# A change to a kernel

A Trainium2 kernel in Tile. Each change is traced through the code before it is run; then its result is given, and at the end why.

## The inputs

The reference program's inputs, by name, type and shape:

~~~text
x: float32 [2, 96, 128, 128]
L0_conv_in_w: float32 [4, 384, 96]
L0_conv_conv_w: float32 [4, 192, 4]
L0_conv_conv_b: float32 [4, 192]
L0_conv_xproj_w: float32 [4, 38, 192]
L0_conv_dt_w: float32 [4, 192, 6]
L0_conv_dt_b: float32 [4, 192]
L0_conv_A_log: float32 [4, 192, 16]
L0_conv_Dp: float32 [4, 192]
L0_conv_outp_w: float32 [4, 96, 192]
L0_conv_fuse_w: float32 [96, 384]
L0_conv_fuse_b: float32 [96]
L0_ffn_W1: float32 [384, 96]
L0_ffn_b1: float32 [384]
L0_ffn_W2: float32 [96, 384]
L0_ffn_b2: float32 [96]
L1_conv_kernel: float32 [96, 96, 3, 3]
L1_ffn_W1: float32 [384, 96]
L1_ffn_b1: float32 [384]
L1_ffn_W2: float32 [96, 384]
L1_ffn_b2: float32 [96]
~~~

## The kernel

This version passes the check below.

~~~python
from contextlib import ExitStack
import numpy as np
import concourse.bass as bass
import concourse.tile as tile
from concourse import mybir
from concourse._compat import with_exitstack
F32 = mybir.dt.float32
F16 = mybir.dt.float16
BF16 = mybir.dt.bfloat16
F8 = mybir.dt.float8e5
AF = mybir.ActivationFunctionType
ALU = mybir.AluOpType
PSUM = bass.MemoryType.PSUM
DRAM = bass.MemoryType.DRAM
NB = 2
C = 96
W = 128
L = W * W
T = 512
NT = L // T
R = T // W
S = 16
RK = 6
DI = 192
HID = 384
PAIRS = ((0, 2), (1, 3))
NG = 3
AHEAD = 3
DTO = 96
@with_exitstack
def tile_metaformer(ctx: ExitStack, tc: tile.TileContext, a: dict, out: bass.AP):
    nc = tc.nc
    cpool = ctx.enter_context(tc.tile_pool(name="const", bufs=1))
    accp = ctx.enter_context(tc.tile_pool(name="accp", bufs=1))
    dpool = ctx.enter_context(tc.tile_pool(name="dram", bufs=2, space=DRAM))
    def const(name, shape):
        t = cpool.tile(list(shape), F32, name=name)
        nc.sync.dma_start(t, a[name])
        return t
    mean_w = cpool.tile([C, C], F32, name="mean_w")
    nc.vector.memset(mean_w, 1.0 / C)
    eps_c = cpool.tile([128, 1], F32, name="eps_c")
    nc.vector.memset(eps_c, 1e-6)
    eps_t = cpool.tile([128, 1], F32, name="eps_t")
    nc.vector.memset(eps_t, 1e-5)
    bcast_w = const("bcast_w", (128, R, C))
    ident = const("ident", (128, 128))
    inz = const("inz", (C, 4, DI))
    convb = const("convb", (128, 2, NG))
    bdw = const("bdw", (128, 2, NG, DTO + 2 * RK))
    cw = const("cw", (128, 2, NG, 2 * S))
    dtw = const("dtw", (2 * RK, 2, NG * 128))
    dtb = const("dtb", (128, 2, NG))
    dskip = const("dskip", (128, 2, NG))
    fuseb = const("fuseb", (C, 1))
    amat = cpool.tile([128, 2, NG, S], F32, name="amat")
    sel = cpool.tile([96, S, 2, 128], BF16, name="sel")
    gmat = cpool.tile([128, 2, NG + 1, C], F32, name="gmat")
    inx = cpool.tile([C, 4, 4, DI], F32, name="inx")
    nc.vector.memset(gmat, 0.0)
    with tc.tile_pool(name="prep", bufs=1) as pp, tc.tile_pool(name="prep_ps", bufs=2, space=PSUM) as pps:
        alog = pp.tile([128, 2, NG, S], F32, name="alog")
        nc.sync.dma_start(alog, a["alog"])
        nc.scalar.activation(alog, alog, AF.Exp)
        nc.vector.tensor_scalar_mul(amat, alog, -1.0)
        onehot = pp.tile([96, 2, S], F32, name="onehot")
        nc.sync.dma_start(onehot, a["onehot"])
        for d in range(2):
            nc.vector.tensor_copy(sel[:, :, d, :], onehot[:, d, :, None].broadcast_to((96, S, 128)))
        inxw = pp.tile([C, 4, DI], F32, name="inxw")
        nc.sync.dma_start(inxw, a["inx"])
        taps = pp.tile([C, 4, 4, DI], F32, name="taps")
        nc.sync.dma_start(taps, a["taps"].broadcast_to((C, 4, 4, DI)))
        for d in range(4):
            nc.vector.tensor_tensor(inx[:, d], taps[:, d], inxw[:, d, None, :].broadcast_to((C, 4, DI)), ALU.mult)
        outw = pp.tile([C, 4, DI], F32, name="outw")
        nc.sync.dma_start(outw, a["outw"])
        fusew = pp.tile([C, 4, C], F32, name="fusew")
        nc.sync.dma_start(fusew, a["fusew"])
        for pi, (da, db) in enumerate(PAIRS):
            pieces = [
                (slice(0, 128), da, 0, 128),
                (slice(0, 64), da, 128, 192),
                (slice(64, 128), db, 0, 64),
                (slice(0, 128), db, 64, 192),
            ]
            for g, (rows, d, lo, hi) in enumerate(pieces):
                ps = pps.tile([128, C], F32, name="ps")
                nc.tensor.matmul(ps[rows, :], outw[:, d, lo:hi], fusew[:, d, :], start=True, stop=True)
                nc.vector.tensor_copy(gmat[rows, pi, g, :], ps[rows, :])
    def layernorm(x, eps, dst, wp, psp, **cast):
        pm = psp.tile([C, T], F32, name="pm", tag="pln", bufs=3)
        nc.tensor.matmul(pm, mean_w, x, start=True, stop=True)
        xm = wp.tile([C, T], F32, name="xm")
        nc.vector.tensor_tensor(xm, x, pm, ALU.subtract)
        sq = wp.tile([C, T], F32, name="sq")
        nc.scalar.activation(sq, xm, AF.Square)
        pv = psp.tile([128, W], F32, name="pv", bufs=1)
        for q in range(R):
            nc.tensor.matmul(
                pv[32 * q : 32 * q + 32, :], mean_w[:, 0:32], sq[:, q * W : (q + 1) * W], start=True, stop=True
            )
        sd = wp.tile([128, W], F32, name="sd")
        nc.scalar.activation(sd, pv, AF.Sqrt, bias=eps)
        nc.vector.reciprocal(sd, sd)
        pr = psp.tile([C, T], F32, name="pr", tag="pln", bufs=3)
        for q in range(R):
            nc.tensor.matmul(pr[:, q * W : (q + 1) * W], bcast_w[:, q, :], sd, start=True, stop=True)
        if len(dst.shape) == 3:
            xm, pr = (v.rearrange("c (h w) -> c h w", w=W) for v in (xm, pr))
        nc.vector.tensor_tensor(dst, xm, pr, ALU.mult, **cast)
    def normalize(b, acc, xnr, xnc):
        blk = 4 * T
        with tc.tile_pool(name="n1", bufs=1) as full, tc.tile_pool(name="n2", bufs=2) as wp, tc.tile_pool(
            name="n_ps", bufs=2, space=PSUM
        ) as psp:
            xn = full.tile([C, L], F32, name="xn")
            for j in range(L // blk):
                sl = bass.ts(j, blk)
                nc.sync.dma_start(acc[:, sl], a["x"][b, :, sl])
            for j in range(L // blk):
                for i in range(4):
                    sl = bass.ds(j * blk + i * T, T)
                    layernorm(acc[:, sl], eps_c[:, 0:1], xn[:, sl], wp, psp)
                sl = bass.ts(j, blk)
                nc.sync.dma_start(xnr[:, sl], xn[:, sl])
            cols = xn.rearrange("c (h w) -> c w h", w=W)
            for j in range(L // blk):
                st = wp.tile([C, blk], F32, name="st")
                half = blk // W // 2
                for i, eng in enumerate((nc.gpsimd.tensor_copy, nc.scalar.copy)):
                    eng(
                        st[:, i * half * W : (i + 1) * half * W].rearrange("c (w h) -> c w h", h=W),
                        cols[:, j * 2 * half + i * half : j * 2 * half + (i + 1) * half, :],
                    )
                nc.sync.dma_start(xnc[:, bass.ts(j, blk)], st)
    def mamba(acc, xnr, xnc):
        with ExitStack() as st:
            pool = lambda n, bufs, **kw: st.enter_context(tc.tile_pool(name=n, bufs=bufs, **kw))
            io, one, two, gen = pool("io", 2), pool("one", 1), pool("two", 2), pool("gen", 6)
            ps_bc, ps_y, ps_m = (pool(n, k, space=PSUM) for n, k in (("ps_bc", 2), ("ps_y", 1), ("ps_m", 3)))
            rows_d = pool("rows_d", 3, space=DRAM)
            hst = one.tile([128, NG, S], F32, name="hst")
            acc_w = acc.rearrange("c (h w) -> c w h", w=W)
            def misc():
                return ps_m.tile([128, T], F32, name="misc")
            def inproj(pi, g, w, src, taps):
                ps = misc()
                for k in taps:
                    se = {"start": k == taps[0], "stop": k == taps[-1]}
                    for d, rows, lo, hi in (
                        ((0, slice(0, 128), 0, 128),),
                        ((0, slice(0, 64), 128, 192), (1, slice(64, 128), 0, 64)),
                        ((1, slice(0, 128), 64, 192),),
                    )[g]:
                        nc.tensor.matmul(ps[rows, :], w(PAIRS[pi][d], k, lo, hi), src[d][:, k : k + T], **se)
                return ps
            def prologue(pi, i, d):
                rev = pi == 1
                lo = L - (i + 1) * T if rev else i * T
                src = []
                for n, dram in (("xa", xnr), ("xb", xnc)):
                    t = io.tile([C, T + 3], F32, name=n)
                    if i == 0:
                        nc.gpsimd.memset(t[:, T : T + 3] if rev else t[:, 0:3], 0.0)
                        nc.sync.dma_start(t[:, 0:T] if rev else t[:, 3 : T + 3], dram[:, lo : lo + T])
                    else:
                        nc.sync.dma_start(t, dram[:, lo : lo + T + 3] if rev else dram[:, lo - 3 : lo + T])
                    src.append(t[:, ::-1] if rev else t)
                yield
                d["xc"], d["sz"], d["dt"], d["dtu"] = [], [], [], []
                ps = []
                for g in range(NG):
                    ps.append(inproj(pi, g, lambda dd, k, lo, hi: inx[:, dd, k, lo:hi], src, (0, 1, 2, 3)))
                    yield
                for g in range(NG):
                    xc = gen.tile([128, T], F32, name="xc")
                    nc.scalar.activation(xc, ps[g], AF.Silu, bias=convb[:, pi, g : g + 1])
                    d["xc"].append(xc)
                for g in range(NG):
                    z = inproj(pi, g, lambda dd, k, lo, hi: inz[:, dd, lo:hi], src, (3,))
                    sz = gen.tile([128, T], F32, name="sz", bufs=5)
                    nc.scalar.activation(sz, z, AF.Silu)
                    d["sz"].append(sz)
                nc.scalar.preload_act_table_set("natural_log_exp_and_others")
                yield
                ps = misc()
                for g in range(NG):
                    nc.tensor.matmul(ps[0 : 2 * S, :], cw[:, pi, g, :], d["xc"][g], start=g == 0, stop=g == NG - 1)
                crow = one.tile([2 * S, T], F32, name="crow")
                nc.scalar.copy(crow, ps[0 : 2 * S, :])
                d["cd"] = rows_d.tile([2 * S, T], F32, name="cd")
                nc.sync.dma_start(d["cd"], crow)
                yield
                ps = misc()
                for g in range(NG):
                    nc.tensor.matmul(ps[0 : DTO + 2 * RK, :], bdw[:, pi, g, :], d["xc"][g], start=g == 0, stop=g == NG - 1)
                parts = two.tile([96, T], BF16, name="parts")
                nc.scalar.copy(parts, ps[0:96, :])
                rest = one.tile([96, T], F32, name="rest")
                nc.vector.tensor_tensor(rest, ps[0:96, :], parts, ALU.subtract)
                dtr = one.tile([2 * RK, T], F32, name="dtr")
                nc.scalar.copy(dtr, ps[DTO : DTO + 2 * RK, :])
                yield
                mid = one.tile([96, T], BF16, name="mid")
                nc.gpsimd.tensor_copy(mid, rest)
                nc.vector.tensor_copy(parts[32:64, :], mid[32:64, :])
                nc.gpsimd.tensor_tensor(parts[64:96, :], rest[64:96, :], mid[64:96, :], ALU.subtract)
                d["parts"] = parts
                yield
                for g in range(NG):
                    ps = misc()
                    nc.tensor.matmul(ps, dtw[:, pi, g * 128 : (g + 1) * 128], dtr, start=True, stop=True)
                    bias = dtb[:, pi, g : g + 1]
                    e = one.tile([128, T], F32, name="e")
                    nc.scalar.activation(e, ps, AF.Abs, bias=bias)
                    dt = gen.tile([128, T], F32, name="dt", bufs=4)
                    nc.scalar.activation(dt, ps, AF.Relu, bias=bias)
                    nc.scalar.activation(e, e, AF.Exp, scale=-1.0)
                    yield
                    q = one.tile([128, T], F32, name="q")
                    nc.vector.tensor_scalar(q, e, 1.0, 1.0, ALU.add, ALU.subtract)
                    ln = one.tile([128, T], F32, name="ln")
                    nc.scalar.activation(ln, e, AF.Ln, bias=1.0)
                    nc.gpsimd.tensor_tensor(q, e, q, ALU.subtract)
                    nc.gpsimd.tensor_tensor(ln, ln, q, ALU.add)
                    nc.gpsimd.tensor_tensor(dt, dt, ln, ALU.add)
                    dtu = gen.tile([128, T], F32, name="dtu", bufs=4)
                    nc.gpsimd.tensor_tensor(dtu, dt, d["xc"][g], ALU.mult)
                    d["dt"].append(dt)
                    d["dtu"].append(dtu)
                    yield
            def c_rows(d, g, s):
                cs = gen.tile([128, 2, T], F32, name="cs", bufs=4)
                for half in range(2) if g == 1 else (slice(None),):
                    rows = slice(half * 64, half * 64 + 64) if g == 1 else half
                    at = s + S * (half if g == 1 else g // 2)
                    n = 64 if g == 1 else 128
                    nc.sync.dma_start(cs[rows], d["cd"][None, at : at + 2, :].broadcast_to((n, 2, T)))
                return cs
            def inputs_of(pi, d, g, s):
                bp = ps_bc.tile([128, 2, T], F32, name="bc")
                for j in range(2):
                    w = sel[:, s + j, :, :].rearrange("k d m -> k (d m)")[:, 64 * g : 64 * g + 128]
                    nc.tensor.matmul(bp[:, j, :], w, d["parts"], start=True, stop=True)
                da = two.tile([128, 2, T], F32, name="da")
                for j in range(2):
                    nc.scalar.activation(da[:, j, :], d["dt"][g], AF.Exp, scale=amat[:, pi, g, s + j : s + j + 1])
                return bp, da
            def scans(i, d, g, s, y, cs, bp, da):
                nc.vector.tensor_tensor(bp, d["dtu"][g][:, None, :].broadcast_to((128, 2, T)), bp, ALU.mult)
                h = two.tile([128, 2, T], F32, name="h")
                for j in range(2):
                    nc.vector.tensor_tensor_scan(
                        h[:, j, :], da[:, j, :], bp[:, j, :],
                        0.0 if i == 0 else hst[:, g, s + j : s + j + 1], ALU.mult, ALU.add,
                    )
                nc.scalar.copy(hst[:, g, s : s + 2], h[:, :, T - 1])
                hc = two.tile([128, 2, T], F32, name="hc")
                nc.gpsimd.tensor_tensor(hc, h, cs, ALU.mult)
                for j in range(2):
                    nc.tensor.matmul(y, ident, hc[:, j, :], start=s + j == 0, stop=s + j == S - 1)
            def finish(pi, i, d, g, y):
                rev = pi == 1
                lo = L - (i + 1) * T if rev else i * T
                t = one.tile([128, T], F32, name=f"yg{g}")
                nc.vector.scalar_tensor_tensor(t, d["xc"][g], dskip[:, pi, g : g + 1], y, ALU.mult, ALU.add)
                nc.gpsimd.tensor_tensor(t, t, d["sz"][g], ALU.mult)
                d["yg"].append(t[:, ::-1] if rev else t)
                yg = d["yg"]
                if g == 1:
                    po = misc()[0:C, :]
                    nc.tensor.matmul(po, gmat[:, pi, 0, :], yg[0], start=True, stop=False)
                    nc.tensor.matmul(po, gmat[:, pi, 1, :], yg[1], start=False, stop=True)
                    dst = acc[:, lo : lo + T]
                    if pi == 0:
                        nc.vector.scalar_tensor_tensor(dst, po, fuseb[:, 0:1], dst, ALU.add, ALU.add)
                    else:
                        nc.vector.tensor_tensor(dst, dst, po, ALU.add)
                elif g == 2:
                    po = misc()[0:C, :]
                    nc.tensor.matmul(po, gmat[:, pi, 2, :], yg[1], start=True, stop=False)
                    nc.tensor.matmul(po, gmat[:, pi, 3, :], yg[2], start=False, stop=True)
                    dst = acc_w[:, lo // W : lo // W + R, :]
                    nc.vector.tensor_tensor(dst, dst, po.rearrange("c (w h) -> c w h", h=W), ALU.add)
            st.enter_context(tc.manual_schedule(engines={mybir.EngineType.Activation}))
            steps = [(pi, i) for pi in range(2) for i in range(NT)]
            units = [(g, s) for g in range(NG) for s in range(0, S, 2)]
            nu = len(units)
            state = [{"yg": []} for _ in steps] + [{}] * 2
            for _ in prologue(*steps[0], state[0]):
                pass
            cs = {k: c_rows(state[0], *units[k]) for k in range(AHEAD)}
            got = inputs_of(steps[0][0], state[0], *units[0])
            for n, (pi, i) in enumerate(steps):
                last = n + 1 == len(steps)
                d, nxt = state[n], state[n + 1]
                ahead = iter(()) if last else prologue(*steps[n + 1], nxt)
                for u, (g, s) in enumerate(units):
                    if s == 0:
                        y = ps_y.tile([128, T], F32, name="y")
                    k = u + AHEAD
                    if k < nu or not last:
                        cs[k] = c_rows(state[n + k // nu], *units[k % nu])
                    if u + 1 < nu:
                        coming = inputs_of(pi, d, *units[u + 1])
                    else:
                        for _ in ahead:
                            pass
                        coming = None if last else inputs_of(steps[n + 1][0], nxt, *units[0])
                    scans(i, d, g, s, y, cs[u], *got)
                    got = coming
                    if s == S - 2:
                        finish(pi, i, d, g, y)
                    if u >= 2:
                        next(ahead, None)
                cs = {k - nu: v for k, v in cs.items() if k >= nu}
    def ffn_and_conv(b, acc):
        with ExitStack() as st:
            pool = lambda n, bufs, **kw: st.enter_context(tc.tile_pool(name=n, bufs=bufs, **kw))
            one, wp = pool("f1", 1), pool("f2", 3)
            psp = pool("f_ps", 2, space=PSUM)
            kw = one.tile([C, 9, C], F32, name="kw")
            nc.sync.dma_start(kw, a["kw"])
            layers = []
            for n in range(2):
                w1f = one.tile([C, HID], F32, name=f"w1f{n}")
                nc.sync.dma_start(w1f, a[f"w1_{n}"])
                w1 = one.tile([C, HID], F8, name=f"w1{n}")
                nc.vector.tensor_copy(w1, w1f, saturate=False)
                w2f = one.tile([128, 3, C], F32, name=f"w2f{n}")
                nc.sync.dma_start(w2f, a[f"w2_{n}"])
                w2 = one.tile([128, 3, C], F8, name=f"w2{n}")
                nc.vector.tensor_copy(w2, w2f, saturate=False)
                bs = []
                for name, rows, cols in ((f"b1_{n}", 128, 3), (f"b2_{n}", C, 1)):
                    bf = one.tile([rows, cols], F32, name=f"f{name}")
                    nc.sync.dma_start(bf, a[name])
                    b8 = one.tile([rows, cols], F8, name=f"q{name}")
                    nc.vector.tensor_copy(b8, bf, saturate=False)
                    bq = one.tile([rows, cols], F32, name=name)
                    nc.vector.tensor_copy(bq, b8)
                    bs.append(bq)
                layers.append((w1, w2, *bs))
            pad = one.tile([C, W + 2, W + 2], F32, name="pad")
            for edge in (pad[:, 0, :], pad[:, W + 1, :], pad[:, :, 0], pad[:, :, W + 1]):
                nc.gpsimd.memset(edge, 0.0)
            def ffn(n, r):
                w1, w2, b1, b2 = layers[n]
                x = acc[:, r * T : (r + 1) * T]
                xq = wp.tile([C, T], F8, name="xq")
                layernorm(x, eps_t[:, 0:1], xq, wp, psp, saturate=False)
                hq = wp.tile([128, 3, T], F8, name="hq")
                for m in range(3):
                    ph = psp.tile([128, T], F32, name="ph")
                    nc.tensor.matmul(ph, w1[:, m * 128 : (m + 1) * 128], xq, start=True, stop=True)
                    h16 = wp.tile([128, T], F16, name="h16")
                    nc.scalar.copy(h16, ph)
                    nc.vector.tensor_scalar(h16, h16, b1[:, m : m + 1], 0.0, ALU.add, ALU.max)
                    nc.vector.tensor_copy(hq[:, m, :], h16, saturate=False)
                po = psp.tile([C, T], F32, name="po")
                for m in range(3):
                    nc.tensor.matmul(po, w2[:, m, :], hq[:, m, :], start=m == 0, stop=m == 2)
                y16 = wp.tile([C, T], F16, name="y16")
                nc.scalar.copy(y16, po)
                nc.vector.tensor_scalar(y16, y16, b2[:, 0:1], None, ALU.add)
                nc.gpsimd.tensor_tensor(x, x, y16, ALU.add)
            for r in range(NT + 1):
                if r < NT:
                    ffn(0, r)
                    layernorm(
                        acc[:, r * T : (r + 1) * T], eps_c[:, 0:1],
                        pad[:, 1 + r * R : 1 + (r + 1) * R, 1 : 1 + W], wp, psp,
                    )
                if r > 0:
                    sl = slice((r - 1) * T, r * T)
                    pc = psp.tile([C, T], F32, name="pc", tag="po")
                    for t in range(9):
                        ky, kx = t // 3, t % 3
                        rows = pad[:, (r - 1) * R + ky : r * R + ky, kx : kx + W]
                        nc.tensor.matmul(pc, kw[:, t, :], rows, start=t == 0, stop=t == 8)
                    nc.vector.tensor_tensor(acc[:, sl], acc[:, sl], pc, ALU.add)
                    ffn(1, r - 1)
                    nc.sync.dma_start(out[b, :, sl], acc[:, sl])
    for b in range(NB):
        acc = accp.tile([C, L], F32, name="acc")
        xnr = dpool.tile([C, L], F32, name="xnr")
        xnc = dpool.tile([C, L], F32, name="xnc")
        normalize(b, acc, xnr, xnc)
        mamba(acc, xnr, xnc)
        ffn_and_conv(b, acc)
def _layout(v):
    f = np.float32
    order = [d for pair in PAIRS for d in pair]
    rows = lambda w: w[order].reshape(2, NG, 128, -1).transpose(2, 0, 1, 3)
    xw = v["L0_conv_xproj_w"]
    bdw = np.zeros((2, 2 * DI, DTO + 2 * RK), f)
    cw = np.zeros((2, 2 * DI, 2 * S), f)
    dtw = np.zeros((2 * RK, 2, 2 * DI), f)
    for pi, pair in enumerate(PAIRS):
        for k, d in enumerate(pair):
            at = slice(k * DI, (k + 1) * DI)
            for copy in range(3):
                to = slice(copy * 32 + k * S, copy * 32 + (k + 1) * S)
                bdw[pi, at, to] = xw[d, RK : RK + S].T
            cw[pi, at, k * S : (k + 1) * S] = xw[d, RK + S :].T
            bdw[pi, at, DTO + k * RK : DTO + (k + 1) * RK] = xw[d, :RK].T
            dtw[k * RK : (k + 1) * RK, pi, at] = v["L0_conv_dt_w"][d].T
    grouped = lambda w: w.reshape(2, NG, 128, -1).transpose(2, 0, 1, 3)
    bcast = np.zeros((128, R, C), f)
    for q in range(R):
        bcast[32 * q, q, :] = 1.0
    out = {
        "x": v["x"].reshape(NB, C, L),
        "bcast_w": bcast,
        "ident": np.eye(128, dtype=f),
        "onehot": np.tile(np.eye(2 * S, dtype=f), (3, 1)).reshape(96, 2, S),
        "inx": v["L0_conv_in_w"][:, :DI].transpose(2, 0, 1),
        "inz": v["L0_conv_in_w"][:, DI:].transpose(2, 0, 1),
        "taps": v["L0_conv_conv_w"].transpose(0, 2, 1)[None],
        "convb": rows(v["L0_conv_conv_b"])[..., 0],
        "bdw": grouped(bdw),
        "cw": grouped(cw),
        "dtw": dtw,
        "dtb": rows(v["L0_conv_dt_b"])[..., 0],
        "alog": rows(v["L0_conv_A_log"]),
        "dskip": rows(v["L0_conv_Dp"])[..., 0],
        "outw": v["L0_conv_outp_w"].transpose(1, 0, 2),
        "fusew": v["L0_conv_fuse_w"].reshape(C, 4, C).transpose(2, 1, 0),
        "fuseb": v["L0_conv_fuse_b"].reshape(C, 1),
        "kw": v["L1_conv_kernel"].transpose(1, 2, 3, 0).reshape(C, 9, C),
    }
    for n in range(2):
        p = f"L{n}_ffn_"
        out[f"w1_{n}"] = v[p + "W1"].T
        out[f"b1_{n}"] = v[p + "b1"].reshape(3, 128).T
        out[f"w2_{n}"] = v[p + "W2"].T.reshape(3, 128, C).transpose(1, 0, 2)
        out[f"b2_{n}"] = v[p + "b2"].reshape(C, 1)
    return {k: np.ascontiguousarray(w) for k, w in out.items()}
def kernel(**inputs):
    import concourse.bacc as bacc
    from concourse.bass_utils import run_bass_kernel_spmd as run
    nc = bacc.Bacc("TRN2", target_bir_lowering=False, num_devices=1)
    arrays, args = {}, {}
    for name, w in _layout({k: np.asarray(w) for k, w in inputs.items()}).items():
        arrays[f"in_{name}_dram"] = w
        args[name] = nc.dram_tensor(f"in_{name}_dram", w.shape, mybir.dt.from_np(w.dtype), kind="ExternalInput").ap()
    out = nc.dram_tensor("out_0_dram", (NB, C, L), F32, kind="ExternalOutput").ap()
    with tile.TileContext(nc) as tc:
        tile_metaformer(tc, args, out)
    r = run(nc, [arrays], core_ids=[0])
    return r.results[0]["out_0_dram"].reshape(NB, C, W, W)
~~~

## The check

Each version is built for the chip and then run in the instruction-level simulator with its race detector on. The run must end, and the outputs must be finite and agree with the reference within bounds. A version can fail by a data race, a semaphore race, a deadlock, NaN or inf, wrong values, a read of memory that it has not written, or a refusal by the build. The simulator fills memory that was never written with NaN and refuses most reads of bytes that still belong to an earlier tile. Tile gives a tile its slot at its first write; tiles of one tag take their slots in the order in which the code first writes them, while other ready work may be reordered; a deadlock over slots is found when the kernel is built. The race detector takes semaphore waits and drains, with what follows from them, as order. Queue order serves between TensorE's matmuls and transposes, except in the row-tile case below; on another engine it does not order a compute instruction's write after an earlier compute instruction's read, whatever the distance. It also counts as data races, when nothing orders them, two engines on one PSUM bank and 32-partition quadrant, reads included; two matmuls from different row tiles of one tiling mode into one bank and quadrant; and two Pool instructions in which different Q7 cores both read or both write the same 16 partitions, the cores being counted from each operand's start partition. A wait on an engine's compute instruction covers its earlier compute instructions. Most reads of SBUF or PSUM bytes last written under another tensor's name are refused, padding included.

## Change 1, to the kernel above

~~~diff
--- before.py
+++ after.py
@@ -1,4 +1,5 @@
 from contextlib import ExitStack
+from functools import partial
 import numpy as np
 import concourse.bass as bass
 import concourse.tile as tile
@@ -25,8 +26,9 @@
 HID = 384
 PAIRS = ((0, 2), (1, 3))
 NG = 3
-AHEAD = 3
-DTO = 96
+AHEAD = 2
+BCO = 32
+NBC = 4 * S
 @with_exitstack
 def tile_metaformer(ctx: ExitStack, tc: tile.TileContext, a: dict, out: bass.AP):
     nc = tc.nc
@@ -47,14 +49,12 @@
     ident = const("ident", (128, 128))
     inz = const("inz", (C, 4, DI))
     convb = const("convb", (128, 2, NG))
-    bdw = const("bdw", (128, 2, NG, DTO + 2 * RK))
-    cw = const("cw", (128, 2, NG, 2 * S))
+    bcw = const("bcw", (128, 2, NG, BCO + NBC))
     dtw = const("dtw", (2 * RK, 2, NG * 128))
     dtb = const("dtb", (128, 2, NG))
     dskip = const("dskip", (128, 2, NG))
     fuseb = const("fuseb", (C, 1))
     amat = cpool.tile([128, 2, NG, S], F32, name="amat")
-    sel = cpool.tile([96, S, 2, 128], BF16, name="sel")
     gmat = cpool.tile([128, 2, NG + 1, C], F32, name="gmat")
     inx = cpool.tile([C, 4, 4, DI], F32, name="inx")
     nc.vector.memset(gmat, 0.0)
@@ -63,10 +63,6 @@
         nc.sync.dma_start(alog, a["alog"])
         nc.scalar.activation(alog, alog, AF.Exp)
         nc.vector.tensor_scalar_mul(amat, alog, -1.0)
-        onehot = pp.tile([96, 2, S], F32, name="onehot")
-        nc.sync.dma_start(onehot, a["onehot"])
-        for d in range(2):
-            nc.vector.tensor_copy(sel[:, :, d, :], onehot[:, d, :, None].broadcast_to((96, S, 128)))
         inxw = pp.tile([C, 4, DI], F32, name="inxw")
         nc.sync.dma_start(inxw, a["inx"])
         taps = pp.tile([C, 4, 4, DI], F32, name="taps")
@@ -138,7 +134,7 @@
         with ExitStack() as st:
             pool = lambda n, bufs, **kw: st.enter_context(tc.tile_pool(name=n, bufs=bufs, **kw))
             io, one, two, gen = pool("io", 2), pool("one", 1), pool("two", 2), pool("gen", 6)
-            ps_bc, ps_y, ps_m = (pool(n, k, space=PSUM) for n, k in (("ps_bc", 2), ("ps_y", 1), ("ps_m", 3)))
+            ps_b, ps_y, ps_m = (pool(n, k, space=PSUM) for n, k in (("ps_b", 1), ("ps_y", 2), ("ps_m", 4)))
             rows_d = pool("rows_d", 3, space=DRAM)
             hst = one.tile([128, NG, S], F32, name="hst")
             acc_w = acc.rearrange("c (h w) -> c w h", w=W)
@@ -186,27 +182,12 @@
                 yield
                 ps = misc()
                 for g in range(NG):
-                    nc.tensor.matmul(ps[0 : 2 * S, :], cw[:, pi, g, :], d["xc"][g], start=g == 0, stop=g == NG - 1)
-                crow = one.tile([2 * S, T], F32, name="crow")
-                nc.scalar.copy(crow, ps[0 : 2 * S, :])
-                d["cd"] = rows_d.tile([2 * S, T], F32, name="cd")
-                nc.sync.dma_start(d["cd"], crow)
-                yield
-                ps = misc()
-                for g in range(NG):
-                    nc.tensor.matmul(ps[0 : DTO + 2 * RK, :], bdw[:, pi, g, :], d["xc"][g], start=g == 0, stop=g == NG - 1)
-                parts = two.tile([96, T], BF16, name="parts")
-                nc.scalar.copy(parts, ps[0:96, :])
-                rest = one.tile([96, T], F32, name="rest")
-                nc.vector.tensor_tensor(rest, ps[0:96, :], parts, ALU.subtract)
-                dtr = one.tile([2 * RK, T], F32, name="dtr")
-                nc.scalar.copy(dtr, ps[DTO : DTO + 2 * RK, :])
-                yield
-                mid = one.tile([96, T], BF16, name="mid")
-                nc.gpsimd.tensor_copy(mid, rest)
-                nc.vector.tensor_copy(parts[32:64, :], mid[32:64, :])
-                nc.gpsimd.tensor_tensor(parts[64:96, :], rest[64:96, :], mid[64:96, :], ALU.subtract)
-                d["parts"] = parts
+                    nc.tensor.matmul(ps[0 : BCO + NBC, :], bcw[:, pi, g, :], d["xc"][g], start=g == 0, stop=g == NG - 1)
+                rows = two.tile([BCO + NBC, T], F32, name="rows")
+                nc.scalar.copy(rows, ps[0 : BCO + NBC, :])
+                d["bcd"] = rows_d.tile([NBC, T], F32, name="bcd")
+                nc.sync.dma_start(d["bcd"], rows[BCO:, :])
+                dtr = rows[0 : 2 * RK, :]
                 yield
                 for g in range(NG):
                     ps = misc()
@@ -230,34 +211,33 @@
                     d["dt"].append(dt)
                     d["dtu"].append(dtu)
                     yield
-            def c_rows(d, g, s):
-                cs = gen.tile([128, 2, T], F32, name="cs", bufs=4)
+            def bc_rows(d, g, s):
+                bc = gen.tile([128, 2, 2, T], F32, name="bc", bufs=4)
                 for half in range(2) if g == 1 else (slice(None),):
                     rows = slice(half * 64, half * 64 + 64) if g == 1 else half
-                    at = s + S * (half if g == 1 else g // 2)
+                    at = 2 * (s + S * (half if g == 1 else g // 2))
                     n = 64 if g == 1 else 128
-                    nc.sync.dma_start(cs[rows], d["cd"][None, at : at + 2, :].broadcast_to((n, 2, T)))
-                return cs
-            def inputs_of(pi, d, g, s):
-                bp = ps_bc.tile([128, 2, T], F32, name="bc")
-                for j in range(2):
-                    w = sel[:, s + j, :, :].rearrange("k d m -> k (d m)")[:, 64 * g : 64 * g + 128]
-                    nc.tensor.matmul(bp[:, j, :], w, d["parts"], start=True, stop=True)
-                da = two.tile([128, 2, T], F32, name="da")
+                    src = d["bcd"][None, at : at + 4, :].broadcast_to((n, 4, T))
+                    nc.sync.dma_start(bc[rows].rearrange("p s k t -> p (s k) t"), src)
+                return bc
+            def decay(pi, d, g, s):
+                da = gen.tile([128, 2, T], F32, name="da", bufs=4)
                 for j in range(2):
                     nc.scalar.activation(da[:, j, :], d["dt"][g], AF.Exp, scale=amat[:, pi, g, s + j : s + j + 1])
-                return bp, da
-            def scans(i, d, g, s, y, cs, bp, da):
-                nc.vector.tensor_tensor(bp, d["dtu"][g][:, None, :].broadcast_to((128, 2, T)), bp, ALU.mult)
-                h = two.tile([128, 2, T], F32, name="h")
+                return da
+            def scans(i, d, g, s, bc, da):
+                bp = ps_b.tile([128, 2, T], F32, name="bp")
+                nc.vector.tensor_tensor(bp, d["dtu"][g][:, None, :].broadcast_to((128, 2, T)), bc[:, :, 0, :], ALU.mult)
                 for j in range(2):
                     nc.vector.tensor_tensor_scan(
-                        h[:, j, :], da[:, j, :], bp[:, j, :],
+                        da[:, j, :], da[:, j, :], bp[:, j, :],
                         0.0 if i == 0 else hst[:, g, s + j : s + j + 1], ALU.mult, ALU.add,
                     )
-                nc.scalar.copy(hst[:, g, s : s + 2], h[:, :, T - 1])
-                hc = two.tile([128, 2, T], F32, name="hc")
-                nc.gpsimd.tensor_tensor(hc, h, cs, ALU.mult)
+                nc.scalar.copy(hst[:, g, s : s + 2], da[:, :, T - 1])
+                hc = bc[:, :, 1, :]
+                nc.gpsimd.tensor_tensor(hc, da, hc, ALU.mult)
+                return hc
+            def sums(s, y, hc):
                 for j in range(2):
                     nc.tensor.matmul(y, ident, hc[:, j, :], start=s + j == 0, stop=s + j == S - 1)
             def finish(pi, i, d, g, y):
@@ -290,8 +270,9 @@
             state = [{"yg": []} for _ in steps] + [{}] * 2
             for _ in prologue(*steps[0], state[0]):
                 pass
-            cs = {k: c_rows(state[0], *units[k]) for k in range(AHEAD)}
-            got = inputs_of(steps[0][0], state[0], *units[0])
+            bc = {k: bc_rows(state[0], *units[k]) for k in range(AHEAD)}
+            da = {k: decay(steps[0][0], state[0], *units[k]) for k in range(2)}
+            late = []
             for n, (pi, i) in enumerate(steps):
                 last = n + 1 == len(steps)
                 d, nxt = state[n], state[n + 1]
@@ -299,22 +280,26 @@
                 for u, (g, s) in enumerate(units):
                     if s == 0:
                         y = ps_y.tile([128, T], F32, name="y")
+                    if u == nu - AHEAD:
+                        for _ in ahead:
+                            pass
                     k = u + AHEAD
                     if k < nu or not last:
-                        cs[k] = c_rows(state[n + k // nu], *units[k % nu])
-                    if u + 1 < nu:
-                        coming = inputs_of(pi, d, *units[u + 1])
-                    else:
-                        for _ in ahead:
-                            pass
-                        coming = None if last else inputs_of(steps[n + 1][0], nxt, *units[0])
-                    scans(i, d, g, s, y, cs[u], *got)
-                    got = coming
+                        bc[k] = bc_rows(state[n + k // nu], *units[k % nu])
+                    k = u + 2
+                    if k < nu or not last:
+                        da[k] = decay(steps[n + k // nu][0], state[n + k // nu], *units[k % nu])
+                    hc = scans(i, d, g, s, bc.pop(u), da.pop(u))
+                    for f in late:
+                        f()
+                    late = [partial(sums, s, y, hc)]
                     if s == S - 2:
-                        finish(pi, i, d, g, y)
-                    if u >= 2:
+                        late.append(partial(finish, pi, i, d, g, y))
+                    if u >= 4:
                         next(ahead, None)
-                cs = {k - nu: v for k, v in cs.items() if k >= nu}
+                bc, da = ({k - nu: v for k, v in m.items()} for m in (bc, da))
+            for f in late:
+                f()
     def ffn_and_conv(b, acc):
         with ExitStack() as st:
             pool = lambda n, bufs, **kw: st.enter_context(tc.tile_pool(name=n, bufs=bufs, **kw))
@@ -394,17 +379,15 @@
     order = [d for pair in PAIRS for d in pair]
     rows = lambda w: w[order].reshape(2, NG, 128, -1).transpose(2, 0, 1, 3)
     xw = v["L0_conv_xproj_w"]
-    bdw = np.zeros((2, 2 * DI, DTO + 2 * RK), f)
-    cw = np.zeros((2, 2 * DI, 2 * S), f)
+    bcw = np.zeros((2, 2 * DI, BCO + NBC), f)
     dtw = np.zeros((2 * RK, 2, 2 * DI), f)
     for pi, pair in enumerate(PAIRS):
         for k, d in enumerate(pair):
             at = slice(k * DI, (k + 1) * DI)
-            for copy in range(3):
-                to = slice(copy * 32 + k * S, copy * 32 + (k + 1) * S)
-                bdw[pi, at, to] = xw[d, RK : RK + S].T
-            cw[pi, at, k * S : (k + 1) * S] = xw[d, RK + S :].T
-            bdw[pi, at, DTO + k * RK : DTO + (k + 1) * RK] = xw[d, :RK].T
+            for j in range(2):
+                to = slice(BCO + k * 2 * S + j, BCO + (k + 1) * 2 * S, 2)
+                bcw[pi, at, to] = xw[d, RK + j * S : RK + (j + 1) * S].T
+            bcw[pi, at, k * RK : (k + 1) * RK] = xw[d, :RK].T
             dtw[k * RK : (k + 1) * RK, pi, at] = v["L0_conv_dt_w"][d].T
     grouped = lambda w: w.reshape(2, NG, 128, -1).transpose(2, 0, 1, 3)
     bcast = np.zeros((128, R, C), f)
@@ -414,13 +397,11 @@
         "x": v["x"].reshape(NB, C, L),
         "bcast_w": bcast,
         "ident": np.eye(128, dtype=f),
-        "onehot": np.tile(np.eye(2 * S, dtype=f), (3, 1)).reshape(96, 2, S),
         "inx": v["L0_conv_in_w"][:, :DI].transpose(2, 0, 1),
         "inz": v["L0_conv_in_w"][:, DI:].transpose(2, 0, 1),
         "taps": v["L0_conv_conv_w"].transpose(0, 2, 1)[None],
         "convb": rows(v["L0_conv_conv_b"])[..., 0],
-        "bdw": grouped(bdw),
-        "cw": grouped(cw),
+        "bcw": grouped(bcw),
         "dtw": dtw,
         "dtb": rows(v["L0_conv_dt_b"])[..., 0],
         "alog": rows(v["L0_conv_A_log"]),
~~~

### Trace

1. The diff, in order.
 - Import of `partial`; `AHEAD = 2`, `BCO = 32`, `NBC = 64`; `DTO` goes.
 - Constants: `bdw`, `cw`, `sel` and the one-hot load go; `bcw` [128,2,3,96] comes.
 - PSUM pools become `ps_b` 1, `ps_y` 2, `ps_m` 4.
 - Prologue: one projection into `rows` [96,T], with DRAM tile `bcd` [64,T] and `dtr` a view of `rows`.
 - `bc_rows` fills `bc` [128,2,2,T], 4 slots. `decay` fills `da`, 4 slots. `scans` writes `bp` in PSUM, scans in place on `da`, and multiplies into the C half of `bc`. `sums` is split off.
 - Main loop: `bc` and `da` are two units ahead; sums and finish go through `late`; the prologue starts at u=4 and is drained at u=22.
 - `_layout`: `bcw` replaces three arrays.

2. Names. `DTO`, `cw`, `bdw`, `sel`, `onehot`, `inputs_of` and `c_rows` have no remaining use. `_layout` supplies `bcw` as `grouped(bcw)`: (2,384,96) becomes (2,3,128,96), then (128,2,3,96), which matches `const("bcw", ...)`. The local `rows` in `prologue` does not touch the `rows` inside `inproj`.

3. Columns of `bcw`. For k=0, j=0, `to` is 32,34,...,62, sixteen columns; j=1 gives 33,...,63. For k=1 they are 64..95. The source `xw[d, 6+16j : 22+16j].T` is (192,16), so the shapes agree. j=0 is B and j=1 is C. The dt columns are 0..5 and 6..11; columns 12..31 are zero, so those output rows are finite zeros.

4. Row addressing. `rows[BCO:, :]` is partitions 32..95, 64 rows, into `bcd` [64,T]. Row 32k+2s+j holds direction k, state s, B or C. `at = 2 * (s + S * ...)` with four rows gives B_s, C_s, B_{s+1}, C_{s+1}. The destination "(s k)" order gives `bc[:, 0, 0]`=B_s, `bc[:, 0, 1]`=C_s, `bc[:, 1, 0]`=B_{s+1}. For g=1, s=4, half 1: at=40, direction 1, partitions 64..127, as group 1 is laid out. For g=2, s=14: at=60, rows 60..63, inside the tile.

5. Matmul legality. The projection writes `ps[0:96]`, 512 fp32 columns, one bank. `dtr = rows[0:12]` meets `dtw` with 12 partitions, both starting at 0. `rows` is fully written by one ScalarE copy before the DMA and the matmuls read it.

6. PSUM banks in mamba. `bp` is 2·512·4 = 4096 bytes, 2 banks; `y` takes 2·1; `misc` takes 4·1. The total is exactly 8.

7. SBUF. Constants: 384+1536+512+3072+2304+3072+384+3072+12288 = 26624 plus about 192 for small ones; acc adds 65536, making 92352. In mamba: `io` about 8320; `one` 192+3·2048+3·2048 = 12480; `two` 4096; `gen` 12288+10240+8192+8192+32768+16384 = 88064. The sum is 205312. The usable part is about 208 KiB, leaving about 7,500 bytes. The other phases gain space from the loss of `sel` and `bdw`.

8. Do four `bc` slots suffice? At u=0 units 0 and 1 are held and unit 2 is loaded. At u=5 unit 7 is loaded while 6, 5 and 4 are live; unit 4 still waits for its `sums`. Unit 3's sums were issued in iteration 4, so its slot's last reader precedes the load. At u=23 unit 25 needs the slot of 21, whose sums ran in iteration 22. For `da`, unit u+2 needs unit u-2, whose last readers are the `hst` copy and the Pool multiply of two iterations earlier. Neither closes a cycle.

9. Prologue timing. It has 1+3+1+1+6 = 12 yields, so 13 calls, u=4..16. At u=22 the drain loop is already empty, and `decay`/`bc_rows` for k=24 find `nxt["dt"][0]` and `nxt["bcd"]`.

10. Could the shared `gen` tags deadlock against the fixed ScalarE order?
 - `dt`, 4 slots: the next step's g=1 at u=12 needs this step's g=0, last read by the decay of unit 7 at u=5. The next g=2 at u=14 needs g=1, last read by unit 15's decay at u=13.
 - `dtu`: next g=2 at u=15 needs g=1's, last read in `scans` of unit 15, issued before `next(ahead)` in that iteration.
 - `sz`, 5 slots: at u=8 the third needs this step's g=0, read in `finish` g=0. That is late from u=7 and runs at u=8 before `next(ahead)`.
 - `xc`, 6 slots: the next g=2 needs the previous step's g=2, finished at u=0.

 Every earlier holder's last access is earlier in the code.

11. `misc`. Three inproj tiles are held from u=5 to u=8 with no finish asking for one before their readers: finish g=2 is at u=0 and g=1 at u=16. At u=8 the z tiles take slot four, then slots released by the Silu activations issued just before.

12. Does `y` get mixed up? At u=8 a new `y` is named, while `partial(sums, s, y, hc)` from u=7 holds the old object. The last product of g=0 and its finish run in iteration 8; the new `y` is first written in iteration 9. Start is at s+j==0 and stop at 15. `finish` bound `pi`, `i`, `d` as values, so finish g=2 at the next step's u=0 uses the old `lo` and `yg`. The final `for f in late` runs within the pools.

13. `yg` tiles have one slot. `yg1` is read by the g=2 finish at u=0 and rewritten at u=16; `yg0` is read at u=16 and rewritten at the next u=8. No overlap.

14. New operands. The `bp` product has two SBUF inputs, both starting at partition 0, and an fp32 PSUM output, legal for VectorE. The scan has one SBUF tensor and one PSUM tensor, within the one-PSUM-input rule. The scan writes `da` over its own first input at identical addresses. Could that corrupt? The Trainium skill's VectorE page ties in-place trouble to partial overlap in 2-port modes of single-source operations; here the overlap is exact and there are two sources. The Pool multiply has only SBUF operands and overwrites `bc[:, :, 1, :]` exactly; each Q7 core handles its own 16 partitions.

15. Races. `bp` is touched only by VectorE, so no second engine meets its banks; with one slot, unit u+1's write follows unit u's scans through the slot release, where Tile places the wait. The C half is read and written by Pool, then read by TensorE, on one tracked tile. The B half is read only by VectorE. `hst` is read by the scan initial and then overwritten by the ScalarE copy, which depends on the scan's output.

16. Values. B was rebuilt from three bf16 parts; it now travels as fp32 by DMA, so precision does not fall. `hst` still takes column T-1 of both states, now from `da` after the scans. The step dictionary shift maps 24,25 to 0,1 for both maps.

17. Weighing. No fault was found. The riskiest new access is the in-place scan on `da` with `hc` laid over `bc`; exact addresses and the four-slot count of step 8 close it. The space margin is the other thin place. The forecast is that the version passes.

Verdict before the run: it passes the check (chance of passing: 88 in 100).

### Result

The version passed the check. It also gave the right result on a Trainium2 chip.

## Why change 1 passed

A near version deadlocked:

~~~text
DeadlockException: Deadlock detected!
Tile acc_33133 (needed by I-33146, InstDMACopy from kernel.py::116) is waiting for a slot of tag 'acc' (without tag= or offset=, a tile's tag is its name) of pool 'accp' (bufs=1); all of that tag's slots are held by acc_139.
Tile dt_1232 (needed by I-1233, InstActivation from kernel.py::199) is waiting for a slot of tag 'dt' (without tag= or offset=, a tile's tag is its name) of pool 'gen' (bufs=4); all of that tag's slots are held by dt_1140, dt_1188, dt_942, dt_958.
[cut]
~~~

From that version to this one:

~~~diff
--- before.py
+++ after.py
@@ -296,5 +296,5 @@
                     if s == S - 2:
                         late.append(partial(finish, pi, i, d, g, y))
-                    if u >= 1:
+                    if u >= 4:
                         next(ahead, None)
                 bc, da = ({k - nu: v for k, v in m.items()} for m in (bc, da))
~~~

The tight place is how early the next step's prologue runs against the four `dt` slots. ScalarE's order is fixed by `tc.manual_schedule`. The next step's third `dt` needs the slot of this step's g=1, whose last reader is the `decay` of unit 15, issued at u=13. With `if u >= 4:` prologue segment m runs at u=m+3, so that third `dt`, in segment 11, is written at u=14, after the decay.

With `if u >= 1:` segment 11 runs at u=11. The `Relu` that writes the tile then stands ahead of the decays of units 14 and 15 on the same ordered engine, and waits for a slot that only they release. The message shows this shape: `dt_1232`, needed by I-1233 (`InstActivation`), waits while `dt_942`, `dt_958`, `dt_1140` and `dt_1188` hold all four slots. Likely these are this step's g=1 and g=2 and the next step's g=0 and g=1. The waiting `acc_33133` is likely only downstream, since `acc` has one buffer.

The deciding rule comes from the code (fixed order, `bufs=4`) and from the stated slot rule: a holder's last reader must precede the new first write in that order. The guard is the only line that differs.

The trace in hindsight. The forecast was right. Step 10 decided it: it placed the next g=1 `dt` at u=12 against unit 7's decay at u=5, and the next g=2 at u=14 against unit 15's at u=13. Both recount correctly, as do step 9's 12 yields and 13 calls over u=4..16. Step 7's 205312 bytes and step 6's 8 banks also recount. The run settles that the in-place scan, the C half reused for `hc` and the space margin are accepted; the chip run also gave the right result. Step 17 named the in-place scan as riskiest, while the near version shows that the prologue's start was the sensitive place, which step 10 had already closed.

To carry over. When a change moves a software-pipelined prologue or its decays under a fixed ScalarE order, list for each shared tag the iteration of the new first write and of the old holder's last reader, and check that the reader is issued first.
